# Attention output normalised in channel-major layout during the expert loop, replacing the transposes in the final combine stage

A Trainium2 kernel in raw Bass, reviewed for correctness before it was run.

## The reference

~~~python
import numpy as np
import jax
import jax.numpy as jnp
def _softmax(x, axis=-1):
    return jax.nn.softmax(x, axis=axis)
def _gelu(x):
    return jax.nn.gelu(x, approximate=True)
def _silu(x):
    return jax.nn.silu(x)
def _sigmoid(x):
    return jax.nn.sigmoid(x)
def _layernorm(x, axis=-1, eps=1e-05):
    m = jnp.mean(x, axis=axis, keepdims=True)
    v = jnp.var(x, axis=axis, keepdims=True)
    return (x - m) / jnp.sqrt(v + eps)
def _scatter_add(tgt, idx, src, axis=0):
    return tgt.at[idx].add(src)
def _segment_sum(src, seg, n):
    return jax.ops.segment_sum(src, seg, n)
kernel_name = 'mk_prb_d1_jaxref_r8_d7edf2'
def setup_inputs(seed: int=0):
    np.random.seed(seed)
    _w = jnp.asarray
    def _L0_attn_setup():
        import jax, jax.numpy as jnp
        import numpy as np
        B, S, E, H = (2, 256, 256, 16)
        D = E // H
        NEG = -1e+30
        def alibi_slopes(n_heads):
            return jnp.asarray(2.0 ** (-8.0 * np.arange(1, n_heads + 1) / n_heads), dtype=jnp.float32)
        key = jax.random.key(seed)
        ks = jax.random.split(key, 5)
        sc = 0.02
        return {'x': jax.random.normal(ks[0], (B, S, E), dtype=jnp.float32), 'Wq': jax.random.normal(ks[1], (E, E), dtype=jnp.float32) * sc, 'Wk': jax.random.normal(ks[2], (E, E), dtype=jnp.float32) * sc, 'Wv': jax.random.normal(ks[3], (E, E), dtype=jnp.float32) * sc, 'Wo': jax.random.normal(ks[4], (E, E), dtype=jnp.float32) * sc, 'bo': jnp.zeros((E,), dtype=jnp.float32)}
    _L0_attn_in = _L0_attn_setup()
    def _L0_ffn_setup():
        import jax, jax.numpy as jnp
        import numpy as np
        TOP_K = 2
        key = jax.random.key(seed)
        ks = jax.random.split(key, 4)
        G, S, F, E, H = (4, 256, 256, 8, 256)
        return {'x': jax.random.normal(ks[0], (G, S, F), dtype=jnp.float32), 'router_logits': jax.random.normal(ks[1], (F, E), dtype=jnp.float32) * 0.02, 'gating_einsum': jax.random.normal(ks[2], (E, 2, H, F), dtype=jnp.float32) * 0.02, 'linear': jax.random.normal(ks[3], (E, H, F), dtype=jnp.float32) * 0.02, 'per_expert_scale': jnp.ones((E,), dtype=jnp.float32), 'router_scale': jnp.ones((F,), dtype=jnp.float32)}
    _L0_ffn_in = _L0_ffn_setup()
    _d = {'L0_attn_x': _L0_attn_in['x'], 'L0_attn_Wq': _L0_attn_in['Wq'], 'L0_attn_Wk': _L0_attn_in['Wk'], 'L0_attn_Wv': _L0_attn_in['Wv'], 'L0_attn_Wo': _L0_attn_in['Wo'], 'L0_attn_bo': _L0_attn_in['bo'], 'L0_ffn_router_logits': _L0_ffn_in['router_logits'], 'L0_ffn_gating_einsum': _L0_ffn_in['gating_einsum'], 'L0_ffn_linear': _L0_ffn_in['linear'], 'L0_ffn_per_expert_scale': _L0_ffn_in['per_expert_scale'], 'L0_ffn_router_scale': _L0_ffn_in['router_scale']}
    _x0 = _d['L0_attn_x']
    _d['L0_attn_x'] = jax.random.normal(jax.random.fold_in(jax.random.key(seed), 1), (4, 1024, 256), dtype=_x0.dtype)
    del _x0
    return _d
def reference(L0_attn_x, L0_attn_Wq, L0_attn_Wk, L0_attn_Wv, L0_attn_Wo, L0_attn_bo, L0_ffn_router_logits, L0_ffn_gating_einsum, L0_ffn_linear, L0_ffn_per_expert_scale, L0_ffn_router_scale):
    def _L0_attn_ref(x, Wq, Wk, Wv, Wo, bo):
        import jax, jax.numpy as jnp
        import numpy as np
        B, S, E, H = (2, 256, 256, 16)
        D = E // H
        NEG = -1e+30
        def alibi_slopes(n_heads):
            return jnp.asarray(2.0 ** (-8.0 * np.arange(1, n_heads + 1) / n_heads), dtype=jnp.float32)
        b, s, e = x.shape
        q = (x @ Wq).reshape(b, s, H, D).transpose(0, 2, 1, 3)
        k = (x @ Wk).reshape(b, s, H, D).transpose(0, 2, 1, 3)
        v = (x @ Wv).reshape(b, s, H, D).transpose(0, 2, 1, 3)
        scores = jnp.einsum('bhqd,bhkd->bhqk', q, k)
        i = jnp.arange(s)[:, None]
        j = jnp.arange(s)[None, :]
        causal = j <= i
        scores = jnp.where(causal[None, None], scores, NEG)
        bias = alibi_slopes(H)[:, None, None] * (j - i).astype(jnp.float32)
        scores = scores + bias[None]
        scores = scores / jnp.sqrt(jnp.float32(D))
        w = jax.nn.softmax(scores, axis=-1)
        ctx = jnp.einsum('bhqk,bhkd->bqhd', w, v).reshape(b, s, e)
        return ctx @ Wo + bo
    def _L0_ffn_ref(x, router_logits, gating_einsum, linear, per_expert_scale, router_scale):
        import jax, jax.numpy as jnp
        import numpy as np
        TOP_K = 2
        G, S, F = x.shape
        E = router_logits.shape[-1]
        H = linear.shape[1]
        k = TOP_K
        dtype = x.dtype
        var = jnp.mean(jnp.square(x.astype(jnp.float32)), axis=-1, keepdims=True)
        router_input = x * jax.lax.rsqrt(var + 1e-06).astype(dtype)
        root_size = jax.lax.rsqrt(jnp.array(F, dtype=dtype))
        router_input = router_input * root_size * router_scale.astype(dtype)
        logits = jnp.einsum('gsd,de->gse', router_input, router_logits.astype(dtype))
        logits32 = logits.astype(jnp.float32)
        probs = jax.nn.softmax(logits32, axis=-1)
        _, choices = jax.lax.approx_max_k(logits32, k=k)
        indicator = jax.nn.one_hot(choices, E, dtype=probs.dtype).sum(axis=-2)
        renorm = jnp.sum(indicator * probs, axis=-1, keepdims=True)
        renorm = jnp.where(renorm > 0.0, renorm, 1.0)
        weights = probs / renorm
        x_flat = x.reshape((-1, F))
        batch_size = G * S
        choices_flat = choices.ravel()
        xs_order = choices_flat.argsort()
        xs_reverse_argsort = xs_order.argsort()
        xs_indices = jnp.repeat(jnp.arange(batch_size), k)[xs_order]
        sorted_xs = x_flat[xs_indices, :]
        choices_oh = jax.nn.one_hot(choices, num_classes=E, dtype=jnp.int32)
        tokens_per_expert = jnp.sum(choices_oh, axis=(0, 1, 2))
        combine_weights = (choices_oh.astype(jnp.float32) * jnp.expand_dims(weights, axis=2)).sum(axis=-1).astype(weights.dtype)
        w_gate = jnp.transpose(gating_einsum, (0, 3, 1, 2)).reshape(E, F, 2 * H)
        gate_out = jax.lax.ragged_dot(sorted_xs, w_gate.astype(dtype), group_sizes=tokens_per_expert)
        gate_out = gate_out.reshape(gate_out.shape[0], 2, H)
        activation = jax.nn.gelu(gate_out[:, 0, :]) * gate_out[:, 1, :]
        expert_outputs = jax.lax.ragged_dot(activation, linear.astype(dtype), group_sizes=tokens_per_expert)
        expert_indices = jnp.repeat(jnp.arange(E), tokens_per_expert, total_repeat_length=expert_outputs.shape[0])
        expert_outputs = expert_outputs * per_expert_scale.astype(expert_outputs.dtype)[expert_indices, None]
        out = expert_outputs[xs_reverse_argsort].reshape((G, S, k, -1))
        out = jnp.einsum('blkd,blk->bld', out, combine_weights, preferred_element_type=out.dtype)
        return out
    x = L0_attn_x
    xn = _layernorm(x, axis=-1)
    x = x + _L0_attn_ref(xn, L0_attn_Wq, L0_attn_Wk, L0_attn_Wv, L0_attn_Wo, L0_attn_bo) + _L0_ffn_ref(xn, L0_ffn_router_logits, L0_ffn_gating_einsum, L0_ffn_linear, L0_ffn_per_expert_scale, L0_ffn_router_scale)
    return x
_drawn_inputs = setup_inputs
def setup_inputs(seed=0):
    import zlib
    import numpy as np
    out = dict(_drawn_inputs(seed))
    spreads = {'L0_attn_bo': (0.0, 0.1),
     'L0_ffn_per_expert_scale': (1.0, 0.6),
     'L0_ffn_router_scale': (1.0, 0.6)}
    factors = {'L0_attn_Wq': 8.0,
     'L0_attn_Wk': 8.0,
     'L0_attn_Wv': 3.573,
     'L0_attn_Wo': 3.581,
     'L0_ffn_router_logits': 5.078,
     'L0_ffn_gating_einsum': 4.379,
     'L0_ffn_linear': 4.382}
    for name, (base, spread) in spreads.items():
        noise = np.random.default_rng([zlib.crc32(name.encode()), seed]).standard_normal(out[name].shape)
        drawn = base * np.exp(spread * noise) if base else spread * noise
        out[name] = jnp.asarray(drawn.astype(out[name].dtype))
    for name, factor in factors.items():
        out[name] = (out[name] * factor).astype(out[name].dtype)
    return out
~~~

## The kernel before

This version passed the check below.

Parts that the change does not touch are left out, as marked.

~~~python
from contextlib import ExitStack
import concourse.bass as bass
from concourse import mybir
import math
import numpy as np
P = 128
F32 = mybir.dt.float32
BF16 = mybir.dt.bfloat16
I32 = mybir.dt.int32
U32 = mybir.dt.uint32
U16 = mybir.dt.uint16
ALU = mybir.AluOpType
ACT = mybir.ActivationFunctionType
AX_X = mybir.AxisListType.X
ds = bass.ds
B, S, D = 4, 1024, 256
NH, HD = 16, 16
TOK = B * S
NT = TOK // P
DH = D // P
NQ = NH // 4
NE, HID = 8, 256
CH = 512
NC = TOK // CH
XR = 4
NST = (2 * TOK + NE * (P - 1)) // P
LN_EPS, RMS_EPS = 1e-5, 1e-6
NEG = -1e30
KT = S // P
Q_PART = [0, 1, 2, 0, 1, 0]
K_PART = [0, 0, 0, 1, 1, 2]
R_ALIBI = 6 * HD
R_MAX = R_ALIBI + 6
ROWS = R_MAX + 3
VW = HD + 1
SCALE = float(HD) ** -0.5
UNITS = [
# ... lines 38 to 47 left out
NU = len(UNITS)
LOW_LAST, HIGH_FIRST = (2, 0), (2, 1)
DIAG = [[c for c, kt, q0, _ in u if q0 == kt * P] for u in UNITS]
MASKED = [sum(map(len, DIAG[:u])) for u in range(NU + 1)]
# ... lines 52 to 60 left out
PV = [pv_pieces(u) for u in range(NU)]
PRING = 3
SRING = 3
RR = 8
AHEAD = 6
FIRST_ROWS = (B * NQ - 1, 5)
PAIRS = 2 * NU
PV_AT = [[] for _ in range(PAIRS)]
# ... lines 69 to 71 left out
PV_LAST = [[], []] + PV_AT[:-3] + [PV_AT[-3] + PV_AT[-2] + PV_AT[-1]]
ITEMS = []
# ... lines 74 to 77 left out
NI = len(ITEMS) + 1
LEAD = 8
# ... lines 80 to 84 left out
PAIR_ITEMS = pair_items()
assert len(PAIR_ITEMS) == PAIRS and sum(map(len, PAIR_ITEMS)) == NI
COUNTS = "counts"
COUNT_AT = (1, 10)
SOFTMAX_AT = (1, 5)
MAP_FROM = 5
MAP_UNITS = (6, 7, 8, 9)
# ... lines 92 to 97 left out
ITEM_NO = item_orders()
EARLY = {(4, place): (0, k) for k, place in enumerate((1, 2, 3, 4, 6))}
EARLY |= {(5 + i, place): (0, 5 + 6 * i + k) for i in range(2) for k, place in enumerate((1, 2, 3, 4, 6, 7))}
EARLY |= {(7, 1): (0, 17)} | {(7, 2 + k): (1, k) for k in range(LEAD)}
N_EARLY = NI - 1 + LEAD
ROWS_AT = {(2, q): (0, (2 * q, 2 * q + 1)) for q in range(3)} | {(4 + k, 1): (1, (2 * k, 2 * k + 1)) for k in range(3)}
assert [ITEM_NO[item] for _, item in sorted(EARLY.items())] == list(range(N_EARLY))
ALONE = ITEM_NO[EARLY[7, 5]]
# ... lines 106 to 117 left out
SCORE_SEQ, SCORE_AT = score_slots()
# ... lines 119 to 130 left out
SCORE_BUF, SCORE_WAS = score_buffers()
T_UNIT, T_HEAD = next((n, h) for (_, n, h), after in zip(SCORE_SEQ[1:], SCORE_SEQ[2:]) if after == ("T", 1))
def head_buffers(nc, ctx, stacks):
    sem = lambda name: ctx.enter_context(nc.semaphore(name))
# ... lines 135 to 140 left out
STACK_DMAS = 2 * len(Q_PART)
def load_rows(sp, scratch, heads, b, hq, products):
    parts_of = scratch["qk"][hq]
    for r in products:
        for side, dst, part in ((0, heads["qs"][hq], Q_PART[r]), (1, heads["ks"][hq], K_PART[r])):
            src = parts_of[part, 4 * HD * side:4 * HD * (side + 1), S * b:S * (b + 1)]
            sp.dma_start(dst[HD * r:HD * (r + 1), :, :], src.rearrange("(h d) t -> d h t", d=HD)).then_inc(heads["stack_in"][hq], 16)
def load_quad(sp, scratch, heads, b, hq):
    load_rows(sp, scratch, heads, b, hq, range(len(Q_PART)))
class Room:
# ... lines 151 to 160 left out
def project(nc, ctx, ins, scratch, keep, heads, ahead):
    sem = lambda name: ctx.enter_context(nc.semaphore(name))
# ... lines 163 to 208 left out
    RING = 2
# ... lines 210 to 214 left out
    def on_sync(sp):
# ... lines 216 to 243 left out
        sp.wait_ge(unused_set, 2)
        sp.dma_start(scratch["map"].rearrange("(p s) c -> p (s c)", p=P), unused[:, :, :].rearrange("p s c -> p (s c)")).then_inc(map_stored, 16)
        sp.dma_start(keep["escale"][:, :], ins["expert_scale"].partition_broadcast(P)).then_inc(map_stored, 16)
        for q in range(NQ):
            sp.dma_start(heads["qs"][q][R_ALIBI:R_MAX, :, :], ins["c_q"][q]).then_inc(heads["const_in"], 16)
            sp.dma_start(heads["ks"][q][R_ALIBI:ROWS, :, :], ins["c_k"]).then_inc(heads["const_in"], 16)
        for c in range(NC):
            stores(c, c % 2, c + XR < NC)
    def on_gpsimd(pool):
        pool.sem_inc(p3_ready, RING)
        pool.memset(ident[:, :], 0.0).then_inc(pool_step, 1)
        pool.memset(mhalf[:, :], -0.5).then_inc(const_set, 1)
        pool.wait_ge(pool_step, 1)
        pool.affine_select(out=ident[:, :], in_=ident[:, :], compare_op=ALU.not_equal, fill=1.0,
                           base=0, pattern=[[-1, P]], channel_multiplier=1).then_inc(const_set, 1)
        for v in vals:
            pool.memset(v.rearrange("p t q h w -> p (t q h) w")[:, :, HD:VW], 1.0).then_inc(ones_set, 1)
        pool.wait_ge(const_set, 2)
        STEPS = 5
        def rstds(c, par):
# ... lines 264 to 269 left out
            pool.wait_ge(rstd_ready, c + 1)
            pool.tensor_tensor(rsq[:, par], rstd[:, par], rstd[:, par], ALU.mult).then_inc(pool_step, 1)
            pool.wait_ge(pool_step, k + 2)
            pool.tensor_tensor(msq[:, par], rsq[:, par], mv[:, par, :, 1], ALU.mult).then_inc(pool_step, 1)
            pool.wait_ge(pool_step, k + 3)
            pool.tensor_scalar(msqe[:, par], msq[:, par], RMS_EPS, None, ALU.add).then_inc(pool_step, 1)
# ... lines 276 to 278 left out
            if c >= 2:
                pool.wait_ge(v_taken, 4 * (c - 1) + RING)
            pool.tensor_scalar(rscaled[:, par], rms[:, par], float(D) ** -0.5, None, ALU.mult).then_inc(rms_ready, 1)
        pool.iota(unused[:, :, 0], pattern=[[0, NST]], base=0, channel_multiplier=1).then_inc(unused_set, 1)
        pool.iota(unused[:, :, 1], pattern=[[1, NST]], base=2 * TOK, channel_multiplier=NST).then_inc(unused_set, 1)
        for c in range(2):
            rstds(c, c)
# ... lines 286 to 299 left out
        pool.iota(early["rank_of"], pattern=[[-1, NE]], base=NE, channel_multiplier=0, allow_small_or_imprecise_dtypes=True).then_inc(mask_set, 1)
        pool.iota(early["tile_no"], pattern=[[1, NST], [0, NE]], base=0, channel_multiplier=0, allow_small_or_imprecise_dtypes=True).then_inc(mask_set, 1)
        pool.memset(early["reset"], 1.0).then_inc(mask_set, 1)
        pool.memset(early["ones"], 1.0).then_inc(mask_set, 1)
# ... lines 304 to 312 left out
    def on_vector(dve):
# ... lines 314 to 326 left out
        def statistics(c, par):
# ... lines 328 to 337 left out
            last.then_inc(mv_ready, 1)
        def normalise(c, par, i):
            dve.wait_ge(mv_ready, c + 1)
            dve.wait_ge(rstd_ready, c + 1)
# ... lines 342 to 366 left out
    def on_scalar(act):
        act.sem_inc(v_taken, RING)
        def evacuate(c, par, dh):
            act.wait_ge(tp_ready, 2 * c + 1 + dh)
            act.activation(xT[:, par, dh], tpsum[:, dh], ACT.Copy).then_inc((xT0_ready, xT1_ready)[dh], 1)
        def first_part(c, q):
            act.wait_ge(qk_ready, 4 * c + q + 1)
            act.wait_ge(parts_stored[q], 16 * (c + 1))
            act.activation(parts[:, q, 0], qkpsum[:, q % 2], ACT.Copy).then_inc(p1_ready, 1)
        def second_part(c, q):
            act.wait_ge(rest_ready, 4 * c + q + 1 + RING)
            act.activation(parts[:, q, 1], rest[:, q % 2], ACT.Copy).then_inc(p2_ready, 1)
        for dh in range(DH):
            evacuate(0, 0, dh)
        act.wait_ge(ones_set, B)
        def body(c, par, nxt, i):
# ... lines 383 to 394 left out
            for t in range(4):
# ... lines 396 to 398 left out
                act.activation(keep["logits"][:, 4 * c + t, :],
                               vpsum[t % 2][:, D:D + NE], ACT.Copy, scale=rscaled[:, par, t:t + 1]).then_inc(v_taken, 1)
        chunks(act, body)
    def on_tensor(pe):
# ... lines 403 to 412 left out
        def early(c, place):
            if (c, place) in EARLY:
                t, k = EARLY[c, place]
                if ITEM_NO[t, k] == 0:
                    pe.wait_ge(heads["const_in"], 16 * 2 * NQ)
                ahead["products"](pe, t, 0, t, k)
        def body(c, par, nxt, i):
# ... lines 420 to 445 left out
    return {"sync": on_sync, "gpsimd": on_gpsimd, "scalar": on_scalar, "vector": on_vector, "tensor": on_tensor}, stored
def gather_rows(pool, scratch, keep, s):
    pool.indirect_dma_start(keep["rows"][:, s % RR], None, scratch["xn"],
                            bass.IndirectOffsetOnAxis(ap=keep["places"][:, s, 0:1].bitcast(U32), axis=0)).then_inc(keep["rows_in"][s % RR], 16)
def attend(nc, ctx, ins, scratch, keep, heads, stored):
    sb = lambda name, shape, dt=F32: ctx.enter_context(nc.sbuf_tensor(name, shape, dt))
    sem = lambda name: ctx.enter_context(nc.semaphore(name))
# ... lines 453 to 498 left out
    RING = 2
# ... lines 500 to 513 left out
    def split_maxima(pool, t):
        top = maxima[:, t % 2].rearrange("p h q -> p (h q)")
        wait_apart(pool, m_taken, ITEM_NO[t, NI - 2] + 1 + RING)
        if t == 0:
            pool.tensor_scalar(ident_b[:, :], keep["ident"][:, :], 1.0, None, ALU.mult).then_inc(ident_set, 1)
        else:
            pool.wait_ge(t_ready, t)
        pool.tensor_scalar(msplit[:, 0], top, -1.0, None, ALU.mult).then_inc(max_step, 1)
        pool.wait_ge(max_step, 4 * t + 1)
        pool.tensor_tensor(mrest[:, :], top, msplit[:, 0], ALU.add).then_inc(max_step, 1)
        pool.wait_ge(max_step, 4 * t + 2)
        pool.tensor_scalar(msplit[:, 1], mrest[:, :], -1.0, None, ALU.mult).then_inc(max_step, 1)
        pool.wait_ge(max_step, 4 * t + 3)
        pool.tensor_tensor(mrest[:, :], mrest[:, :], msplit[:, 1], ALU.add).then_inc(max_step, 1)
        pool.wait_ge(max_step, 4 * t + 4)
        pool.tensor_scalar(msplit[:, 2], mrest[:, :], -1.0, None, ALU.mult).then_inc(max_split, 1)
    def max_item(dve, t, hq, k):
        n = ITEM_NO[t, k]
# ... lines 532 to 540 left out
        last.then_inc(m_taken, 1)
    def turned(act, t):
        act.wait_ge(t_ready, t + 1)
        act.activation(mparts[:, t % 2, :], score_bank(("T", t))[0:12 * KT, 0:P], ACT.Copy).then_inc(t_taken, 1)
    def score_buffer(pe, *user):
        was = SCORE_WAS[user]
# ... lines 547 to 554 left out
    def products(pe, t, b, hq, k):
# ... lines 556 to 563 left out
        if k == 0:
            pe.wait_ge(stack_in[hq], 16 * STACK_DMAS * (b + 1))
        pe.wait_ge(m_taken, n + 2 if n < ALONE else n + 1)
        if n == ALONE:
            pe.wait_ge(t_taken, 1)
# ... lines 569 to 581 left out
    def on_sync(sp):
# ... lines 583 to 588 left out
        def body(t, b, hq, has):
# ... lines 590 to 600 left out
            if t == B * NQ - 2:
                sp.wait_ge(entries_out, 16 * 2 * NT)
                sp.dma_start(keep["places"][:, :, :].rearrange("p s c -> p (s c)"), scratch["map"].rearrange("(p s) c -> p (s c)", p=P)).then_inc(keep["places_in"], 16)
            if t == MAP_FROM:
                sp.wait_ge(routed, 1)
# ... lines 606 to 808 left out
    def on_scalar(act):
# ... lines 810 to 812 left out
        def exp(n, u, h):
            m = 4 * n + h
            act.wait_ge(s_ready, m + 1)
            if h == 0:
                act.wait_ge(pv_done, n + 1)
            act.activation(probs[:, u % PRING, h], score_bank(("S", n, h)), ACT.Exp, scale=SCALE).then_inc(exp_done, 1)
        for h in range(4):
            exp(0, 0, h)
        exp(1, 1, 0)
        def body(t, b, hq, has):
            for j in range(1, NU + 1):
# ... lines 824 to 827 left out
                if j < NU or has(1):
                    for h in range(1 if j == 1 else 0, 4):
# ... lines 830 to 832 left out
                        if (j, h) == (3 if has(1) else 4, 2):
                            if t == 0:
                                project_over(act)
                            act.wait_ge(low_done, t + 1)
                            act.activation(keep["ctxT"][:, ds(t, 1), 0:CH].rearrange("p a c -> p (a c)"), cpsum[:, :], ACT.Copy).then_inc(ctx_taken, 1)
            if has(1):
                exp(NU * t + NU + 1, 1, 0)
            if not has(1):
                stored["first_xT"](act)
            act.wait_ge(pv_done, NU * t + NU + PRING)
            act.activation(keep["ctxT"][:, ds(t, 1), CH:S].rearrange("p a c -> p (a c)"), cpsum[:, :], ACT.Copy).then_inc(ctx_taken, 1)
        steps(act, body)
    def on_tensor(pe):
# ... lines 846 to 856 left out
        def scores(n, hq, u, h):
# ... lines 858 to 861 left out
            last.then_inc(s_ready, 1)
        def weighted(t, b, hq, u, half):
            n = NU * t + u
            pieces, needs = PV[u][half]
            if half == 0:
                pe.wait_ge(exp_done, 4 * n + 4 + SRING)
            if (u, half) == (0, 0):
                pe.wait_ge(ctx_taken, 2 * t + 1)
                pe.wait_ge(cleared, 1)
            if (u, half) == HIGH_FIRST:
                pe.wait_ge(ctx_taken, 2 * t + 2)
            if needs:
                pe.wait_ge(masked, MASKED[NU] * t + MASKED[u] + needs)
# ... lines 875 to 889 left out
        def body(t, b, hq, has):
            for p in range(PAIRS):
# ... lines 892 to 894 left out
                for h in (2 * (p % 2), 2 * (p % 2) + 1):
# ... lines 896 to 899 left out
                    if h % 2 == 0:
                        if (t, p) == COUNT_AT:
                            count_item()
                        for ahead, k in PAIR_ITEMS[p]:
                            if has(ahead):
                                products(pe, t + ahead, *quad(b, hq, ahead), k)
                for u0, half in PV_AT[p] if has(1) else PV_LAST[p]:
                    if not has(1) and (u0, half) == (NU - 1, 0):
                        stored["first_rows"](pe)
                    weighted(t, b, hq, u0, half)
        steps(pe, body)
    ahead = {"RING": RING, "m_taken": m_taken, "maxima_rows": maxima_rows, "split_maxima": split_maxima, "max_item": max_item, "turned": turned, "products": products,
             "junk": junk, "pv_done": pv_done, "ctx_taken": ctx_taken, "routed": routed}
    return {"sync": on_sync, "gpsimd": on_gpsimd, "scalar": on_scalar, "vector": on_vector, "tensor": on_tensor}, ahead
def experts(nc, ctx, ins, scratch, keep, last_weights, attention):
    sem = lambda name: ctx.enter_context(nc.semaphore(name))
    first_probs = Room(keep["probs"][:, 0].rearrange("p h c -> p (h c)"))
    w_gu = keep["w_gu"]
    w_down, rows, y, places = keep["w_down"], keep["rows"], keep["y"], keep["places"]
    w_in, rows_in = keep["w_down_in"], keep["rows_in"]
    xT = first_probs([P, 2, DH, P])
    gate = first_probs([P, 2, HID])
    hT = first_probs([P, 2, DH, P])
    w_now = [a.rearrange("p (a c) -> p a c", a=DH) for a in (keep["mask"][:, :], attention["junk"][:, :, :].rearrange("p a s -> p (a s)").bitcast(F32))]
    tp, gu, yp = keep["spsum"], keep["gu"], keep["yp"]
    y_out = [sem(f"y_out{i}") for i in range(RR)]
    y_free, passed = sem("y_free"), sem("passed4")
    tp_ready, xT_ready = sem("tps_ready"), sem("xTs_ready")
    gu_ready, gate_ready, hT_ready, w_ready = sem("gu_ready"), sem("gate_ready"), sem("hT_ready"), sem("w_now_ready")
    yp_ready, y_ready = sem("yp_ready"), sem("y_ready")
    done = {"y_out": y_out, "xT_ready": xT_ready, "hT_ready": hT_ready, "y_ready": y_ready, "yp_ready": yp_ready, "w_ready": w_ready, "tp": tp, "gu": gu, "ctx_taken": attention["ctx_taken"]}
    def on_sync(sp):
        sp.sem_inc(y_free, RR)
        sp.wait_ge(attention["pv_done"], PRING + NU * B * NQ)
        sp.dma_start(last_weights["w_o"][:, :, :], ins["w_o"]).then_inc(last_weights["in"], 16)
        sp.dma_start(last_weights["bias"][:, :], ins["bo"].partition_broadcast(P)).then_inc(last_weights["in"], 16)
        x_rows = ins["x"].rearrange("(g p) d -> p g d", p=P)
        for g in range(0, NT, KT):
            sp.dma_start(last_weights["x"][:, g:g + KT], x_rows[:, g:g + KT, :]).then_inc(last_weights["x_in"], 16)
    def on_gpsimd(pool):
        def gather(s):
            if s >= RR:
                pool.wait_ge(tp_ready, s - RR + 1)
            gather_rows(pool, scratch, keep, s)
        def scatter(s):
            pool.wait_ge(y_ready, s + 1)
            pool.indirect_dma_start(scratch["y"], bass.IndirectOffsetOnAxis(ap=places[:, s, 1:2].bitcast(U32), axis=0),
                                    y[:, s % RR], None).then_inc(y_out[s % RR], 16)
        def landed(s):
            pool.wait_ge(y_out[s % RR], 16 * (s // RR + 1))
            pool.sem_inc(y_free, 1)
        for s in range(NST):
            if s >= RR - 1:
                landed(s - RR + 1)
            scatter(s)
            if s + AHEAD < NST:
                gather(s + AHEAD)
    def xT_copy(act, s):
        act.wait_ge(tp_ready, s + 1)
        act.activation(xT[:, s % 2].rearrange("p a t -> p (a t)"), tp[:, s % 2, 0:D], ACT.Copy).then_inc(xT_ready, 1)
    def rows_T(pe, s):
        pe.wait_ge(rows_in[s % RR], 16 * (s // RR + 1))
        for dh in range(DH):
            last = pe.transpose(tp[:, s % 2, dh * P:(dh + 1) * P], rows[:, s % RR, dh * P:(dh + 1) * P], keep["ident"][:, :])
        last.then_inc(tp_ready, 1)
    def first_rows(pe):
        for s in range(2):
            rows_T(pe, s)
    def first_xT(act):
        for s in range(2):
            xT_copy(act, s)
    done["first_rows"], done["first_xT"] = first_rows, first_xT
    def on_scalar(act):
        def gelu(s):
            act.wait_ge(gu_ready, s + 1)
            act.activation(gate[:, s % 2], gu[:, s % 2, 0:HID], ACT.Gelu_apprx_tanh).then_inc(gate_ready, 1)
        def store(s):
            act.wait_ge(yp_ready, s + 1)
            act.wait_ge(y_free, s + 1)
            act.activation(y[:, s % RR], yp[:, s % 2, 0:D], ACT.Copy).then_inc(y_ready, 1)
        for s in range(NST):
            gelu(s)
            if s + 2 < NST:
                xT_copy(act, s + 2)
            if s >= 1:
                store(s - 1)
        store(NST - 1)
    def on_vector(dve):
        def weights(s):
            e = dve.value_load(keep["tile_expert"][0:1, s:s + 1], min_val=0, max_val=NE - 1)
            dve.tensor_copy(w_now[s % 2].rearrange("p a c -> p (a c)"), w_gu[:, ds(e * DH, DH)].rearrange("p a c -> p (a c)")).then_inc(w_ready, 1)
        dve.wait_ge(keep["w_gu_in"], 16 * NE)
        dve.wait_ge(attention["routed"], 1)
        dve.wait_ge(attention["m_taken"], max(ITEM_NO.values()) + 1 + attention["RING"])
        weights(0)
        weights(1)
        for s in range(NST):
            dve.wait_ge(gate_ready, s + 1)
            dve.tensor_tensor(hT[:, s % 2].rearrange("p a t -> p (a t)"), gu[:, s % 2, HID:2 * HID], gate[:, s % 2], ALU.mult).then_inc(hT_ready, 1)
            if s + 2 < NST:
                weights(s + 2)
    def on_tensor(pe):
        def expert_of(s):
            return pe.value_load(keep["tile_expert"][0:1, s:s + 1], min_val=0, max_val=NE - 1)
        def gate_up(s):
            pe.wait_ge(xT_ready, s + 1)
            pe.wait_ge(w_ready, s + 1)
            for c in range(2 * HID // P):
                for dh in range(DH):
                    last = pe.matmul(gu[:, s % 2, P * c:P * (c + 1)], w_now[s % 2][:, dh, P * c:P * (c + 1)],
                                     xT[:, s % 2, dh], start=dh == 0, stop=dh == DH - 1)
            last.then_inc(gu_ready, 1)
        def down(s, e):
            pe.wait_ge(hT_ready, s + 1)
            if s >= 2:
                pe.wait_ge(y_ready, s - 1)
            for dh in range(DH):
                last = pe.matmul(yp[:, s % 2, 0:D], hT[:, s % 2, dh], w_down[:, ds(e * DH + dh, 1)].rearrange("p a c -> p (a c)"),
                                 start=dh == 0, stop=dh == DH - 1)
            last.then_inc(yp_ready, 1)
        pe.wait_ge(attention["routed"], 1)
        going = expert_of(0)
        for s in range(NST):
            gate_up(s)
            if s + 2 < NST:
                rows_T(pe, s + 2)
            if s == 1:
                pe.wait_ge(w_in, 16 * NE)
            if s >= 1:
                down(s - 1, going)
                going = expert_of(s)
        down(NST - 1, going)
    return {"sync": on_sync, "gpsimd": on_gpsimd, "scalar": on_scalar, "vector": on_vector, "tensor": on_tensor}, done
def combine(nc, ctx, ins, scratch, keep, last_weights, before, out):
    done_w = Room(keep["w_gu"][:, :, :].rearrange("p e h -> p (e h)"))
    done_stacks = Room(keep["stacks"][:, 0:2].rearrange("p i s h t -> p (i s h t)").bitcast(F32))
    sem = lambda name: ctx.enter_context(nc.semaphore(name))
    NP = NT // 2
    YR = 4
    LAG = 2
    AR = LAG + 2
    LOADS = 3
    w_o, bias, w_in = last_weights["w_o"], last_weights["bias"], last_weights["in"]
    xr, x_in = last_weights["x"], last_weights["x_in"]
    wts = done_w([P, YR, 2, 2])
    inv = done_w([P, 2, NH])
    ctxn = done_w([P, 2, NH, HD])
    ctxnT = done_w([P, 2, 2, D])
    yk = done_w([P, YR, 2, 2, D])
    yw = done_stacks([P, 2, 2, 2, D])
    y01 = done_stacks([P, 2, 2, D])
    xb = done_stacks([P, 2, 2, D])
    acc = done_stacks([P, AR, 2, D])
    done = done_stacks([P, 2, 2, D])
    sumsT = keep["sumsT"]
    backT, proj = before["tp"], before["gu"]
    loaded = [sem(f"loaded{i}") for i in range(YR)]
    out_done = [sem(f"out_done{i}") for i in range(2)]
    sumsT_ready, inv_ready, norm_ready = sem("sumsT_ready"), sem("inv_ready"), sem("norm_ready")
    backT_ready, ctxnT_ready, proj_ready = sem("backT_ready"), sem("ctxnT_ready"), sem("proj_ready")
    xb_ready, yw_ready, y01_ready = sem("xb_ready"), sem("yw_ready"), sem("y01_ready")
    acc_ready, pair_done, passed = sem("acc_ready"), sem("pair_done"), sem("passed5")
    y_rows = [scratch["y"][k * TOK:(k + 1) * TOK].rearrange("(g p) d -> p g d", p=P) for k in range(2)]
    out_rows = out.rearrange("(g p) d -> p g d", p=P)
    flat = lambda a: a.rearrange("p t d -> p (t d)")
    def on_sync(sp):
        def load(n):
            if n >= YR:
                sp.wait_ge(yw_ready, n - YR + 1)
            for k in range(2):
                sp.dma_start(yk[:, n % YR, k], y_rows[k][:, 2 * n:2 * n + 2, :]).then_inc(loaded[n % YR], 16)
            sp.dma_start(wts[:, n % YR], keep["weight"][:, :, 2 * n:2 * n + 2]).then_inc(loaded[n % YR], 16)
        for m in range(RR):
            sp.wait_ge(before["y_out"][m], 16 * len(range(m, NST, RR)))
        sp.wait_ge(before["w_ready"], NST)
        for n in range(YR):
            load(n)
        for n in range(NP):
            if n + YR < NP:
                load(n + YR)
            sp.wait_ge(pair_done, n + 1)
            sp.dma_start(out_rows[:, 2 * n:2 * n + 2, :], done[:, n % 2]).then_inc(out_done[n % 2], 16)
        for i in range(2):
            sp.wait_ge(out_done[i], 16 * (NP // 2))
    def on_gpsimd(pool):
        pool.wait_ge(w_in, 32)
        pool.wait_ge(x_in, 16 * (NT // KT))
        pool.wait_ge(before["yp_ready"], NST)
        def with_bias(n):
            if n >= 2:
                pool.wait_ge(acc_ready, n - 1)
            pool.tensor_tensor(xb[:, n % 2], xr[:, 2 * n:2 * n + 2, :], bias[:, :].rearrange("p (a d) -> p a d", a=1).to_broadcast([P, 2, D]), ALU.add).then_inc(xb_ready, 1)
        def both_rows(n):
            pool.wait_ge(yw_ready, n + 1)
            if n >= 2:
                pool.wait_ge(pair_done, n - 1)
            pool.tensor_tensor(flat(y01[:, n % 2]), flat(yw[:, n % 2, 0]), flat(yw[:, n % 2, 1]), ALU.add).then_inc(y01_ready, 1)
        for n in range(NP + LAG):
            if n < NP:
                with_bias(n)
            if n >= LAG:
                both_rows(n - LAG)
    def on_tensor(pe):
        pe.wait_ge(w_in, 32)
        pe.wait_ge(before["ctx_taken"], 1 + 2 * B * NQ)
        def turn(n):
            b, p = n // (KT // 2), n % (KT // 2)
            if n > 0:
                pe.wait_ge(norm_ready, n)
            for t in range(2):
                for q in range(NQ):
                    last = pe.transpose(sumsT[:, t, P * q:P * (q + 1)], keep["ctxT"][:, NQ * b + q, P * (2 * p + t):P * (2 * p + t + 1)], keep["ident"][:, :])
            last.then_inc(sumsT_ready, 1)
        def turn_back(n):
            pe.wait_ge(norm_ready, n + 1)
            for t in range(2):
                for dh in range(DH):
                    last = pe.transpose(backT[:, n % 2, D * t + P * dh:D * t + P * (dh + 1)],
                                        ctxn[:, t].rearrange("p h w -> p (h w)")[:, P * dh:P * (dh + 1)], keep["ident"][:, :])
            last.then_inc(backT_ready, 1)
        def project_pair(n):
            pe.wait_ge(ctxnT_ready, n + 1)
            if n >= 2:
                pe.wait_ge(acc_ready, n - 1)
            for t in range(2):
                for dh in range(DH):
                    last = pe.matmul(proj[:, n % 2, D * t:D * (t + 1)], ctxnT[:, n % 2, t, P * dh:P * (dh + 1)], w_o[:, dh],
                                     start=dh == 0, stop=dh == DH - 1)
            last.then_inc(proj_ready, 1)
        turn(0)
        pe.wait_ge(before["xT_ready"], NST)
        pe.wait_ge(before["hT_ready"], NST)
        for n in range(NP):
            turn_back(n)
            if n + 1 < NP:
                turn(n + 1)
            if n > 0:
                project_pair(n - 1)
        project_pair(NP - 1)
    def on_scalar(act):
        def turned(n):
            act.wait_ge(backT_ready, n + 1)
            if n >= 2:
                act.wait_ge(proj_ready, n - 1)
            act.activation(flat(ctxnT[:, n % 2]), backT[:, n % 2], ACT.Copy).then_inc(ctxnT_ready, 1)
        def weighted_rows(n):
            act.wait_ge(loaded[n % YR], 16 * LOADS * (n // YR + 1))
            if n >= 2:
                act.wait_ge(y01_ready, n - 1)
            for k in range(2):
                for t in range(2):
                    last = act.activation(yw[:, n % 2, k, t], yk[:, n % YR, k, t], ACT.Copy, scale=wts[:, n % YR, k, t:t + 1])
            last.then_inc(yw_ready, 1)
        for n in range(NP + LAG):
            if n < NP:
                turned(n)
            if n >= LAG:
                weighted_rows(n - LAG)
    def on_vector(dve):
        dve.wait_ge(w_in, 32)
        def normalise(n):
            dve.wait_ge(sumsT_ready, n + 1)
            heads = sumsT[:, :, :].rearrange("p t (h w) -> p t h w", w=32)
            for t in range(2):
                dve.reciprocal(inv[:, t], heads[:, t, :, HD]).then_inc(inv_ready, 1)
            if n > 0:
                dve.wait_ge(backT_ready, n)
            dve.wait_ge(inv_ready, 2 * n + 2)
            for t in range(2):
                last = dve.tensor_tensor(ctxn[:, t], heads[:, t, :, 0:HD],
                                         inv[:, t].rearrange("p (h a) -> p h a", a=1).to_broadcast([P, NH, HD]), ALU.mult)
            last.then_inc(norm_ready, 1)
        def total_up(n):
            dve.wait_ge(proj_ready, n + 1)
            dve.wait_ge(xb_ready, n + 1)
            if n >= AR:
                dve.wait_ge(pair_done, n - AR + 1)
            dve.tensor_tensor(flat(acc[:, n % AR]), proj[:, n % 2], flat(xb[:, n % 2]), ALU.add).then_inc(acc_ready, 1)
        def with_rows(n):
            dve.wait_ge(acc_ready, n + 1)
            dve.wait_ge(y01_ready, n + 1)
            if n >= 2:
                dve.wait_ge(out_done[n % 2], 16 * (n // 2))
            dve.tensor_tensor(flat(done[:, n % 2]), flat(y01[:, n % 2]), flat(acc[:, n % AR]), ALU.add).then_inc(pair_done, 1)
        normalise(0)
        for n in range(NP):
            if n + 1 < NP:
                normalise(n + 1)
            if n > 0:
                total_up(n - 1)
            if n > LAG:
                with_rows(n - 1 - LAG)
        total_up(NP - 1)
        for n in range(NP - 1 - LAG, NP):
            with_rows(n)
    return {"sync": on_sync, "gpsimd": on_gpsimd, "scalar": on_scalar, "vector": on_vector, "tensor": on_tensor}
def build(nc, ins, out):
    with ExitStack() as ctx:
        sb = lambda name, shape, dt=F32: ctx.enter_context(nc.sbuf_tensor(name, shape, dt))
        keep = {
            "ident": sb("ident", [P, P]),
            "mhalf": sb("mhalf", [P, NT]),
            "mask": sb("mask", [P, S]),
            "logits": sb("logits", [P, NT, NE]),
            "weight": sb("weight", [P, 2, NT]),
            "slot": sb("slot", [P, 2, NT], I32),
            "entries": sb("entries", [P, 2, NT, 2], I32),
            "tile_expert": sb("tile_expert", [1, NST], I32),
            "places": sb("places", [P, NST, 2], I32),
            "escale": sb("escale", [P, NE]),
            "w_gu": sb("w_gu", [P, NE * DH, 2 * HID]),
            "ctxT": sb("ctxT", [P, B * NQ, S]),
            "stacks": sb("stacks", [P, NQ, 2, 4, S], BF16),
            "w_down_in": ctx.enter_context(nc.semaphore("w_down_in")),
            "rows_in": [ctx.enter_context(nc.semaphore(f"rows_in{i}")) for i in range(RR)],
            "places_in": ctx.enter_context(nc.semaphore("places_in")),
            "w_gu_in": ctx.enter_context(nc.semaphore("w_gu_in")),
        }
        scratch = {
            "xn": nc.dram_tensor("xn_rows", [TOK, D], F32).ap(),
            "qk": nc.dram_tensor("qk_parts", [NQ, 3, P, TOK], BF16).ap(),
            "map": nc.dram_tensor("slot_map", [NST * P, 2], I32).ap(),
            "y": nc.dram_tensor("expert_rows", [2 * TOK + NST * P, D], F32).ap(),
        }
        room = keep["w_gu_room"] = Room(keep["w_gu"][:, :, :].rearrange("p e h -> p (e h)"))
        keep["route"] = {"rank_of": room([P, NE]), "tile_no": room([1, NST, NE]), "reset": room([P, NE, NT]),
                         "ones": room([P, P], BF16), "tri": room([P, P], BF16)}
        words = lambda a: a.rearrange("p i s h t -> p (i s h t)").bitcast(F32)
        done_stacks = Room(words(keep["stacks"][:, 0:2]))
        keep["w_down"] = done_stacks([P, NE * DH, D])
        keep["rows"] = done_stacks([P, RR, D])
        keep["y"] = done_stacks([P, RR, D])
        heads = head_buffers(nc, ctx, keep["stacks"])
        keep["probs"] = sb("probs", [P, PRING, 4, CH])
        last_vals = sb("last_vals", [P, KT, NQ, 4, VW])
        keep["vals"] = [Room(keep["ctxT"][:, NQ * (b + 1):NQ * (b + 2) - 1].rearrange("p t s -> p (t s)"))([P, KT, NQ, 4, VW]) for b in range(B - 1)]
        keep["vals"].append(last_vals[:, :, :, :, :])
        keep["x_in"] = Room(keep["w_gu"][:, NE * DH // 2:].rearrange("p e h -> p (e h)"))([P, XR, 4, D])
        banks = ctx.enter_context(nc.psum_tensor("banks", [P, 8, CH], F32))
        keep["mpsum"] = banks[:, 0:4].rearrange("p (a b) c -> p a (b c)", a=2)
        keep["spsum"], keep["cpsum"] = banks[:, 4:7], banks[:, 7]
        keep["gu"], keep["yp"], keep["sumsT"] = banks[:, 0:2], banks[:, 2:4], banks[:, 6:8]
        second_probs = Room(keep["probs"][:, 1].rearrange("p h c -> p (h c)"))
        last_weights = {"w_o": second_probs([P, DH, D]), "bias": second_probs([P, D]), "x": words(keep["stacks"][:, 2:4]).rearrange("p (t d) -> p t d", d=D),
                        "in": ctx.enter_context(nc.semaphore("wo_in")), "x_in": ctx.enter_context(nc.semaphore("x_rows_in"))}
        stored = {}
        attention, ahead = attend(nc, ctx, ins, scratch, keep, heads, stored)
        projection, done = project(nc, ctx, ins, scratch, keep, heads, ahead)
        stored.update(done)
        tiles, done = experts(nc, ctx, ins, scratch, keep, last_weights, ahead)
        stored.update(first_rows=done["first_rows"], first_xT=done["first_xT"])
        last = combine(nc, ctx, ins, scratch, keep, last_weights, done, out)
        block = ctx.enter_context(nc.Block())
        @block.sync
        def _(sp):
            projection["sync"](sp)
            attention["sync"](sp)
            tiles["sync"](sp)
            last["sync"](sp)
        @block.gpsimd
        def _(pool):
            projection["gpsimd"](pool)
            attention["gpsimd"](pool)
            tiles["gpsimd"](pool)
            last["gpsimd"](pool)
        @block.scalar
        def _(act):
            projection["scalar"](act)
            attention["scalar"](act)
            tiles["scalar"](act)
            last["scalar"](act)
# ... lines 1271 to 1300 left out
def kernel(L0_attn_x, L0_attn_Wq, L0_attn_Wk, L0_attn_Wv, L0_attn_Wo, L0_attn_bo, L0_ffn_router_logits,
# ... lines 1302 to 1326 left out
    for name, a in arrays.items():
        ap = nc.dram_tensor(name, a.shape, mybir.dt.from_np(a.dtype), kind="ExternalInput").ap()
        ins[name[3:]] = ap.bitcast(BF16) if a.dtype == np.uint16 else ap
    out = nc.dram_tensor("out", (TOK, D), F32, kind="ExternalOutput").ap()
# ... lines 1331 to 1334 left out
~~~

## The change

The final stage used to transpose each attention context tile, divide by the softmax sums, transpose back and then project. The change moves the division under the expert loop. SP stores the per-head sums to a DRAM scratch, reads them back broadcast over 16 partitions per head, and closes the 32-row head strips up into dense 128-channel tiles, while the vector engine takes reciprocals and multiplies between expert steps 14 and 45. The combine stage can then feed those tiles straight to the `w_o` matmul, with no PE transposes and no scalar copies.

~~~diff
--- before.py
+++ after.py
@@ -921,22 +921,57 @@
     gate = first_probs([P, 2, HID])
     hT = first_probs([P, 2, DH, P])
     w_now = [a.rearrange("p (a c) -> p a c", a=DH) for a in (keep["mask"][:, :], attention["junk"][:, :, :].rearrange("p a s -> p (a s)").bitcast(F32))]
     tp, gu, yp = keep["spsum"], keep["gu"], keep["yp"]
+    in_last_vals = Room(keep["vals"][B - 1].rearrange("p t q h w -> p (t q h w)"))
+    over = [in_last_vals([P, S]) for _ in range(2)]
+    third_probs = Room(keep["probs"][:, 2].rearrange("p h c -> p (h c)"))
+    sums = [third_probs([P, S])] + [keep["ctxT"][:, 2 * m] for m in range(2 * B - 1)]
+    sums_out, sums_in, over_in, over_set, sums_set = sem("sums_out"), sem("sums_in"), sem("over_in"), sem("over_set"), sem("sums_set")
+    HALVES = 4
+    FIRST_SUMS = 14
     y_out = [sem(f"y_out{i}") for i in range(RR)]
     y_free, passed = sem("y_free"), sem("passed4")
     tp_ready, xT_ready = sem("tps_ready"), sem("xTs_ready")
     gu_ready, gate_ready, hT_ready, w_ready = sem("gu_ready"), sem("gate_ready"), sem("hT_ready"), sem("w_now_ready")
     yp_ready, y_ready = sem("yp_ready"), sem("y_ready")
-    done = {"y_out": y_out, "xT_ready": xT_ready, "hT_ready": hT_ready, "y_ready": y_ready, "yp_ready": yp_ready, "w_ready": w_ready, "tp": tp, "gu": gu, "ctx_taken": attention["ctx_taken"]}
+    done = {"y_out": y_out, "xT_ready": xT_ready, "hT_ready": hT_ready, "y_ready": y_ready, "yp_ready": yp_ready, "w_ready": w_ready, "tp": tp, "gu": gu, "sums": sums, "sums_set": sums_set}
     def on_sync(sp):
         sp.sem_inc(y_free, RR)
         sp.wait_ge(attention["pv_done"], PRING + NU * B * NQ)
         sp.dma_start(last_weights["w_o"][:, :, :], ins["w_o"]).then_inc(last_weights["in"], 16)
         sp.dma_start(last_weights["bias"][:, :], ins["bo"].partition_broadcast(P)).then_inc(last_weights["in"], 16)
         x_rows = ins["x"].rearrange("(g p) d -> p g d", p=P)
         for g in range(0, NT, KT):
             sp.dma_start(last_weights["x"][:, g:g + KT], x_rows[:, g:g + KT, :]).then_inc(last_weights["x_in"], 16)
+        sp.wait_ge(attention["ctx_taken"], 1 + 2 * B * NQ)
+        for b in range(B):
+            for h in range(4):
+                sp.dma_start(scratch["sums"][b].rearrange("(q h) t -> h q t", h=4)[h:h + 1],
+                             keep["ctxT"][32 * h + HD:32 * h + HD + 1, NQ * b:NQ * (b + 1), :]).then_inc(sums_out, 16)
+        sp.wait_ge(sums_out, 16 * 4 * B)
+        for m in range(2 * B):
+            close_up(sp, m)
+    def close_up(sp, m):
+        b, dh = m // 2, m % 2
+        if m >= 2:
+            sp.wait_ge(sums_set, 2 * (m - 1))
+        heads = scratch["sums"][b][8 * dh:8 * (dh + 1)].rearrange("(g a) t -> g a t", a=1).to_broadcast([8, HD, S])
+        sp.dma_start(over[m % 2], heads).then_inc(over_in, 16)
+        if m >= 1:
+            sp.wait_ge(sums_in, 16 * 8 * m)
+        for g in range(8):
+            sp.dma_start(sums[m][HD * g:HD * (g + 1), :], keep["ctxT"][32 * (g % 4):32 * (g % 4) + HD, 2 * m + g // 4, :]).then_inc(sums_in, 16)
+    def normalise(dve, k):
+        m, j = k // HALVES, k % HALVES
+        half = slice(CH * (j % 2), CH * (j % 2 + 1))
+        if j < 2:
+            dve.wait_ge(over_in, 16 * (m + 1))
+            dve.reciprocal(over[m % 2][:, half], over[m % 2][:, half]).then_inc(over_set, 1)
+        else:
+            dve.wait_ge(sums_in, 16 * 8 * (m + 1))
+            dve.wait_ge(over_set, 2 * m + 2)
+            dve.tensor_tensor(sums[m][:, half], sums[m][:, half], over[m % 2][:, half], ALU.mult).then_inc(sums_set, 1)
     def on_gpsimd(pool):
         def gather(s):
             if s >= RR:
                 pool.wait_ge(tp_ready, s - RR + 1)
@@ -997,8 +1032,10 @@
             dve.wait_ge(gate_ready, s + 1)
             dve.tensor_tensor(hT[:, s % 2].rearrange("p a t -> p (a t)"), gu[:, s % 2, HID:2 * HID], gate[:, s % 2], ALU.mult).then_inc(hT_ready, 1)
             if s + 2 < NST:
                 weights(s + 2)
+            if 0 <= s - FIRST_SUMS < HALVES * 2 * B:
+                normalise(dve, s - FIRST_SUMS)
     def on_tensor(pe):
         def expert_of(s):
             return pe.value_load(keep["tile_expert"][0:1, s:s + 1], min_val=0, max_val=NE - 1)
         def gate_up(s):
@@ -1041,23 +1078,18 @@
     LOADS = 3
     w_o, bias, w_in = last_weights["w_o"], last_weights["bias"], last_weights["in"]
     xr, x_in = last_weights["x"], last_weights["x_in"]
     wts = done_w([P, YR, 2, 2])
-    inv = done_w([P, 2, NH])
-    ctxn = done_w([P, 2, NH, HD])
-    ctxnT = done_w([P, 2, 2, D])
     yk = done_w([P, YR, 2, 2, D])
     yw = done_stacks([P, 2, 2, 2, D])
     y01 = done_stacks([P, 2, 2, D])
     xb = done_stacks([P, 2, 2, D])
     acc = done_stacks([P, AR, 2, D])
     done = done_stacks([P, 2, 2, D])
-    sumsT = keep["sumsT"]
-    backT, proj = before["tp"], before["gu"]
+    proj, sums = before["gu"], before["sums"]
     loaded = [sem(f"loaded{i}") for i in range(YR)]
     out_done = [sem(f"out_done{i}") for i in range(2)]
-    sumsT_ready, inv_ready, norm_ready = sem("sumsT_ready"), sem("inv_ready"), sem("norm_ready")
-    backT_ready, ctxnT_ready, proj_ready = sem("backT_ready"), sem("ctxnT_ready"), sem("proj_ready")
+    proj_ready = sem("proj_ready")
     xb_ready, yw_ready, y01_ready = sem("xb_ready"), sem("yw_ready"), sem("y01_ready")
     acc_ready, pair_done, passed = sem("acc_ready"), sem("pair_done"), sem("passed5")
     y_rows = [scratch["y"][k * TOK:(k + 1) * TOK].rearrange("(g p) d -> p g d", p=P) for k in range(2)]
     out_rows = out.rearrange("(g p) d -> p g d", p=P)
@@ -1100,76 +1132,34 @@
             if n >= LAG:
                 both_rows(n - LAG)
     def on_tensor(pe):
         pe.wait_ge(w_in, 32)
-        pe.wait_ge(before["ctx_taken"], 1 + 2 * B * NQ)
-        def turn(n):
+        pe.wait_ge(before["hT_ready"], NST)
+        pe.wait_ge(before["sums_set"], 2 * 2 * B)
+        def project_pair(n):
             b, p = n // (KT // 2), n % (KT // 2)
-            if n > 0:
-                pe.wait_ge(norm_ready, n)
-            for t in range(2):
-                for q in range(NQ):
-                    last = pe.transpose(sumsT[:, t, P * q:P * (q + 1)], keep["ctxT"][:, NQ * b + q, P * (2 * p + t):P * (2 * p + t + 1)], keep["ident"][:, :])
-            last.then_inc(sumsT_ready, 1)
-        def turn_back(n):
-            pe.wait_ge(norm_ready, n + 1)
-            for t in range(2):
-                for dh in range(DH):
-                    last = pe.transpose(backT[:, n % 2, D * t + P * dh:D * t + P * (dh + 1)],
-                                        ctxn[:, t].rearrange("p h w -> p (h w)")[:, P * dh:P * (dh + 1)], keep["ident"][:, :])
-            last.then_inc(backT_ready, 1)
-        def project_pair(n):
-            pe.wait_ge(ctxnT_ready, n + 1)
             if n >= 2:
                 pe.wait_ge(acc_ready, n - 1)
             for t in range(2):
                 for dh in range(DH):
-                    last = pe.matmul(proj[:, n % 2, D * t:D * (t + 1)], ctxnT[:, n % 2, t, P * dh:P * (dh + 1)], w_o[:, dh],
+                    last = pe.matmul(proj[:, n % 2, D * t:D * (t + 1)], sums[2 * b + dh][:, P * (2 * p + t):P * (2 * p + t + 1)], w_o[:, dh],
                                      start=dh == 0, stop=dh == DH - 1)
             last.then_inc(proj_ready, 1)
-        turn(0)
-        pe.wait_ge(before["xT_ready"], NST)
-        pe.wait_ge(before["hT_ready"], NST)
         for n in range(NP):
-            turn_back(n)
-            if n + 1 < NP:
-                turn(n + 1)
-            if n > 0:
-                project_pair(n - 1)
-        project_pair(NP - 1)
+            project_pair(n)
     def on_scalar(act):
-        def turned(n):
-            act.wait_ge(backT_ready, n + 1)
-            if n >= 2:
-                act.wait_ge(proj_ready, n - 1)
-            act.activation(flat(ctxnT[:, n % 2]), backT[:, n % 2], ACT.Copy).then_inc(ctxnT_ready, 1)
         def weighted_rows(n):
             act.wait_ge(loaded[n % YR], 16 * LOADS * (n // YR + 1))
             if n >= 2:
                 act.wait_ge(y01_ready, n - 1)
             for k in range(2):
                 for t in range(2):
                     last = act.activation(yw[:, n % 2, k, t], yk[:, n % YR, k, t], ACT.Copy, scale=wts[:, n % YR, k, t:t + 1])
             last.then_inc(yw_ready, 1)
-        for n in range(NP + LAG):
-            if n < NP:
-                turned(n)
-            if n >= LAG:
-                weighted_rows(n - LAG)
+        for n in range(NP):
+            weighted_rows(n)
     def on_vector(dve):
         dve.wait_ge(w_in, 32)
-        def normalise(n):
-            dve.wait_ge(sumsT_ready, n + 1)
-            heads = sumsT[:, :, :].rearrange("p t (h w) -> p t h w", w=32)
-            for t in range(2):
-                dve.reciprocal(inv[:, t], heads[:, t, :, HD]).then_inc(inv_ready, 1)
-            if n > 0:
-                dve.wait_ge(backT_ready, n)
-            dve.wait_ge(inv_ready, 2 * n + 2)
-            for t in range(2):
-                last = dve.tensor_tensor(ctxn[:, t], heads[:, t, :, 0:HD],
-                                         inv[:, t].rearrange("p (h a) -> p h a", a=1).to_broadcast([P, NH, HD]), ALU.mult)
-            last.then_inc(norm_ready, 1)
         def total_up(n):
             dve.wait_ge(proj_ready, n + 1)
             dve.wait_ge(xb_ready, n + 1)
             if n >= AR:
@@ -1180,19 +1170,13 @@
             dve.wait_ge(y01_ready, n + 1)
             if n >= 2:
                 dve.wait_ge(out_done[n % 2], 16 * (n // 2))
             dve.tensor_tensor(flat(done[:, n % 2]), flat(y01[:, n % 2]), flat(acc[:, n % AR]), ALU.add).then_inc(pair_done, 1)
-        normalise(0)
-        for n in range(NP):
-            if n + 1 < NP:
-                normalise(n + 1)
-            if n > 0:
-                total_up(n - 1)
-            if n > LAG:
-                with_rows(n - 1 - LAG)
-        total_up(NP - 1)
-        for n in range(NP - 1 - LAG, NP):
-            with_rows(n)
+        for n in range(NP + LAG):
+            if n < NP:
+                total_up(n)
+            if n >= LAG:
+                with_rows(n - LAG)
     return {"sync": on_sync, "gpsimd": on_gpsimd, "scalar": on_scalar, "vector": on_vector, "tensor": on_tensor}
 def build(nc, ins, out):
     with ExitStack() as ctx:
         sb = lambda name, shape, dt=F32: ctx.enter_context(nc.sbuf_tensor(name, shape, dt))
@@ -1218,8 +1202,9 @@
         scratch = {
             "xn": nc.dram_tensor("xn_rows", [TOK, D], F32).ap(),
             "qk": nc.dram_tensor("qk_parts", [NQ, 3, P, TOK], BF16).ap(),
             "map": nc.dram_tensor("slot_map", [NST * P, 2], I32).ap(),
+            "sums": nc.dram_tensor("head_sums", [B, NH, S], F32).ap(),
             "y": nc.dram_tensor("expert_rows", [2 * TOK + NST * P, D], F32).ap(),
         }
         room = keep["w_gu_room"] = Room(keep["w_gu"][:, :, :].rearrange("p e h -> p (e h)"))
         keep["route"] = {"rank_of": room([P, NE]), "tile_no": room([1, NST, NE]), "reset": room([P, NE, NT]),
@@ -1237,9 +1222,9 @@
         keep["x_in"] = Room(keep["w_gu"][:, NE * DH // 2:].rearrange("p e h -> p (e h)"))([P, XR, 4, D])
         banks = ctx.enter_context(nc.psum_tensor("banks", [P, 8, CH], F32))
         keep["mpsum"] = banks[:, 0:4].rearrange("p (a b) c -> p a (b c)", a=2)
         keep["spsum"], keep["cpsum"] = banks[:, 4:7], banks[:, 7]
-        keep["gu"], keep["yp"], keep["sumsT"] = banks[:, 0:2], banks[:, 2:4], banks[:, 6:8]
+        keep["gu"], keep["yp"] = banks[:, 0:2], banks[:, 2:4]
         second_probs = Room(keep["probs"][:, 1].rearrange("p h c -> p (h c)"))
         last_weights = {"w_o": second_probs([P, DH, D]), "bias": second_probs([P, D]), "x": words(keep["stacks"][:, 2:4]).rearrange("p (t d) -> p t d", d=D),
                         "in": ctx.enter_context(nc.semaphore("wo_in")), "x_in": ctx.enter_context(nc.semaphore("x_rows_in"))}
         stored = {}
~~~

## The check

The check is the build for the chip, then a run in the instruction-level simulator with its race detector on. The run must end, and the outputs must be finite and agree with the reference within bounds. The ways it can end:

A. it passes
B. a data race: two accesses to the same memory (SBUF, PSUM or DRAM) that nothing orders, a PSUM bank conflict among them
C. a semaphore race: a wait that different increments can meet, or an increment or clear that is not ordered with a wait and can change what the wait sees
D. deadlock or hang: instructions wait on each other for ever, whether the build finds the cycle, the simulator stops, or the run times out
E. NaN or inf turns up in an output or on the way
F. wrong values: finite, but they differ from the reference by more than the check allows
G. a read of memory that was never written or still holds another tile's data, or an access out of bounds
H. the build refuses the kernel: no space, an operand or instruction that the hardware rules do not allow, or a check of the builder such as low-precision accumulation
I. the chip stops the program with an error

## The review, before the run

**Layout.** `close_up(m)` has b = m // 2 and dh = m % 2. It reads slot `2 * m + g // 4` = 4b + 2dh + g//4 at strip `32 * (g % 4)`, which is head 8dh + g. It writes that to rows 16g..16g+15. `heads` takes the sums of heads 8dh..8dh+7, 16 copies each, so `over` has the same row order. `sums[2 * b + dh]` against `w_o[:, dh]` is the contraction the old `ctxnT` gave. Safe.

**Room.** `last_vals` holds 8·4·4·17 = 2176 words and the two `over` tiles need 2048. `probs[:, 2]` holds 2048 and `sums[0]` needs 1024. Five semaphores are added and five removed. Safe.

**First reuse of those buffers.** SP has passed `pv_done` at its total and `ctx_taken` at 1 + 32. PE reads of `last_vals` and `probs`, and the scalar writes of `ctxT`, are therefore finished. Safe.

**`scratch["sums"]`.** 16 stores cover every (b, head). `sp.wait_ge(sums_out, 16 * 4 * B)` waits for all 256 increments before any readback. Safe.

**`sums[m]` in `ctxT`.** For m ≥ 1 it is slot 2(m-1), last read by `close_up(m - 1)`. `sp.wait_ge(sums_in, 16 * 8 * m)` comes when exactly 8m such DMAs have been issued, so it proves all of them landed. The vector wait at `16 * 8 * (m + 1)` is exact too, because the next eight are issued only after that same count. Safe.

**`over` reuse.** `close_up(m)` waits `sums_set` ≥ 2(m-1), which means both multiplies of m-2 are done. Safe as a WAR.

**`over_in`: the place that deserves the least trust.** It is one semaphore for two buffers. For m = 0, SP issues `sp.dma_start(over[m % 2], heads).then_inc(over_in, 16)` and then eight `sums_in` DMAs. For m = 1 the guard `if m >= 2` is skipped, so the second `over` DMA goes out with no wait on the first. The `sums_in` wait comes only afterwards.

Both DMAs can be in flight, and DVE's `dve.wait_ge(over_in, 16 * (m + 1))` for m = 0 asks for 16. Either DMA's increments, or a mixture, can meet it.

It recurs for every later m. Issuing DMA m+1 needs `sums_set` ≥ 2m, which proves only that `over` DMA m-1 was consumed, not DMA m. The Trainium skill's page "DMA: Bandwidth & Descriptors" says completion is not FIFO per issuing engine and asks for one semaphore per in-flight slot.

Elsewhere the kernel follows that: `loaded[n % YR]`, `out_done[n % 2]`, `rows_in[s % RR]` and `y_out[s % RR]`. At step 14 both loads have probably landed, so values would be right, but a detector judges the order, not the timing.

**Shape of that DMA.** The destination is [128, 1024] and the source [8, 16, 1024]. The element order agrees, but the other visible DMAs match shapes. A strict builder could refuse this one.

**Vector counts.** NST = 71; k = s - 14 covers 0..31, so `over_set` and `sums_set` both reach 16. PE waits `2 * 2 * B` = 16. No cycle: DVE for m needs `close_up(m)`, which needs only normalise(m-2).

**Combine.** `proj` reuses banks 0 and 1 after `hT_ready` at NST, which also covers gelu's reads through `gate_ready`. Dropping the `xT_ready` wait is harmless, since `tp` is no longer reused and `gate_up` already waits for it. `yw` overlays `w_down`; the scalar engine's `store(NST - 1)` has waited for the last `down`. `acc` overlays `rows` behind `proj_ready`. `done` overlays `y` behind `y01_ready`, which reaches back to the `y_out` waits. `total_up(n)` needs `pair_done` ≥ n-3 and n-2 are already issued. Pool and DVE with LAG 2 do not block each other.

**Numerics.** The division becomes the same reciprocal and multiply in fp32, applied before the projection as before. Every element read has been written.

Chances: A 0.27, B 0.09, C 0.51, D 0.02, E 0.01, F 0.02, G 0.02, H 0.05, I 0.01.

Forecast: C

## The result

The version failed with a semaphore race.

~~~text
SemaphoreRace: DVE (I-6894) waits for semaphore $179 over_in >= 16, which can be met by SP (I-455) (incremented it to 16) and also by SP (I-464) (incremented it to 32): on hardware the wait may pass after either.
~~~

## The repair

A later version passed the same check. Against the failing version:

~~~diff
--- before.py
+++ after.py
@@ -920,19 +920,20 @@
     xT = first_probs([P, 2, DH, P])
     gate = first_probs([P, 2, HID])
     hT = first_probs([P, 2, DH, P])
     w_now = [a.rearrange("p (a c) -> p a c", a=DH) for a in (keep["mask"][:, :], attention["junk"][:, :, :].rearrange("p a s -> p (a s)").bitcast(F32))]
     tp, gu, yp = keep["spsum"], keep["gu"], keep["yp"]
     in_last_vals = Room(keep["vals"][B - 1].rearrange("p t q h w -> p (t q h w)"))
     over = [in_last_vals([P, S]) for _ in range(2)]
     third_probs = Room(keep["probs"][:, 2].rearrange("p h c -> p (h c)"))
     sums = [third_probs([P, S])] + [keep["ctxT"][:, 2 * m] for m in range(2 * B - 1)]
-    sums_out, sums_in, over_in, over_set, sums_set = sem("sums_out"), sem("sums_in"), sem("over_in"), sem("over_set"), sem("sums_set")
+    sums_out, sums_in, over_set, sums_set = sem("sums_out"), sem("sums_in"), sem("over_set"), sem("sums_set")
+    over_in = [sem(f"over_in{i}") for i in range(2)]
     HALVES = 4
     FIRST_SUMS = 14
     y_out = [sem(f"y_out{i}") for i in range(RR)]
     y_free, passed = sem("y_free"), sem("passed4")
     tp_ready, xT_ready = sem("tps_ready"), sem("xTs_ready")
     gu_ready, gate_ready, hT_ready, w_ready = sem("gu_ready"), sem("gate_ready"), sem("hT_ready"), sem("w_now_ready")
     yp_ready, y_ready = sem("yp_ready"), sem("y_ready")
     done = {"y_out": y_out, "xT_ready": xT_ready, "hT_ready": hT_ready, "y_ready": y_ready, "yp_ready": yp_ready, "w_ready": w_ready, "tp": tp, "gu": gu, "sums": sums, "sums_set": sums_set}
     def on_sync(sp):
@@ -950,28 +951,28 @@
                              keep["ctxT"][32 * h + HD:32 * h + HD + 1, NQ * b:NQ * (b + 1), :]).then_inc(sums_out, 16)
         sp.wait_ge(sums_out, 16 * 4 * B)
         for m in range(2 * B):
             close_up(sp, m)
     def close_up(sp, m):
         b, dh = m // 2, m % 2
         if m >= 2:
             sp.wait_ge(sums_set, 2 * (m - 1))
         heads = scratch["sums"][b][8 * dh:8 * (dh + 1)].rearrange("(g a) t -> g a t", a=1).to_broadcast([8, HD, S])
-        sp.dma_start(over[m % 2], heads).then_inc(over_in, 16)
+        sp.dma_start(over[m % 2], heads).then_inc(over_in[m % 2], 16)
         if m >= 1:
             sp.wait_ge(sums_in, 16 * 8 * m)
         for g in range(8):
             sp.dma_start(sums[m][HD * g:HD * (g + 1), :], keep["ctxT"][32 * (g % 4):32 * (g % 4) + HD, 2 * m + g // 4, :]).then_inc(sums_in, 16)
     def normalise(dve, k):
         m, j = k // HALVES, k % HALVES
         half = slice(CH * (j % 2), CH * (j % 2 + 1))
         if j < 2:
-            dve.wait_ge(over_in, 16 * (m + 1))
+            dve.wait_ge(over_in[m % 2], 16 * (m // 2 + 1))
             dve.reciprocal(over[m % 2][:, half], over[m % 2][:, half]).then_inc(over_set, 1)
         else:
             dve.wait_ge(sums_in, 16 * 8 * (m + 1))
             dve.wait_ge(over_set, 2 * m + 2)
             dve.tensor_tensor(sums[m][:, half], sums[m][:, half], over[m % 2][:, half], ALU.mult).then_inc(sums_set, 1)
     def on_gpsimd(pool):
         def gather(s):
             if s >= RR:
                 pool.wait_ge(tp_ready, s - RR + 1)
~~~

## Why

**The fault.** One semaphore, `over_in`, counts the loads of two buffers, and two of those loads can be in flight together. The lines are `sp.dma_start(over[m % 2], heads).then_inc(over_in, 16)` in `close_up` and `dve.wait_ge(over_in, 16 * (m + 1))` in `normalise`.

**How the message arises.** The order on SP, in code order from the first trip:

1. `close_up` for m = 0 skips both guards, `if m >= 2` and `if m >= 1`. It issues the `over[0]` load, then eight `sums_in` DMAs.
2. `close_up` for m = 1 also skips `if m >= 2`. It issues the `over[1]` load at once. Its wait `sp.wait_ge(sums_in, 16 * 8 * m)` stands after that load, and it counts a different semaphore.

The tool's numbers fit this. I-455 is the m = 0 load, the eight row DMAs take the next eight numbers, and I-464 is the m = 1 load. They bring the count to 16 and 32 in the simulator's order.

On DVE, a wait for 16 on this semaphore exists only for m = 0. Nothing between the two loads waits for the first to finish. The value 16 can therefore come from the first load, from the second, or from a mixture. That is the report: the wait "can be met by" either. DVE could then start the reciprocal on `over[0]` on the strength of the load of `over[1]`.

By the code the same gap remains for later trips up to m = 6. Load m + 1 is issued after `sums_set` reaches 2m, which shows that tile m - 1 is finished and says nothing about load m. Trip m = 7 has no load after it. The tool reported only m = 0.

**Why `sums_in` is different.** It too is one semaphore over many DMAs. SP, however, waits for exactly the count already issued before it issues the next eight. Each threshold can then be reached only when every DMA up to it has landed. The repaired version keeps these lines unchanged and passes.

**The repair.** `over_in` becomes a list of two semaphores. The load increments `over_in[m % 2]`, and DVE waits for `16 * (m // 2 + 1)` on the same one. All three edits are needed, and the diff holds nothing else.

On one of these semaphores the load after m is m + 2. SP issues it only after `sums_set` reaches 2(m + 1), which the second multiply of tile m supplies. That multiply follows DVE's wait on load m in DVE's own program. At most one load per semaphore is then in flight, and each wait stands before the next increment.

This is a cure. The wait now proves that the buffer about to be read has landed.

**What is not settled.** The wait for 16 is written for both j = 0 and j = 1 of m = 0, and the message does not say which one I-6894 is. Waiting on SP for `16 * m` of `over_in` before each load should also close the gap with a single semaphore, at the price of serial loads; not run.

## On a chip

Yes, it could: by the Trainium skill's page "DMA: Bandwidth & Descriptors", two in-flight DMAs sharing one semaphore can pass a wait before the first has landed (stale reads were seen on trn2), and an HWDGE copy that uses fewer than 16 engines has the missing increments posted at once. If these loads run on 8 engines, as outer sizes 128 and 8 suggest, issuing both would reach 16 with no data landed, and the reciprocal could take stale words and spoil a tile of attention output. Since DVE first waits at expert step 14, the first two loads may usually have landed by then; no chip run is shown.

## The review in hindsight

The forecast was right and named the cause. The deciding step was asking, for m = 1, what stands before the second load: "the guard `if m >= 2` is skipped, so the second `over` DMA goes out with no wait on the first." Setting that beside the threshold of 16 for m = 0 gave the reported pair of increments.

The contrast with `sums_in`, whose wait precedes the next issue at the exact count, rightly cleared the other shared semaphore.

Two small flaws remain. "It recurs for every later m" goes one too far, because m = 7 has no following load. The doubt over the [128, 1024] against [8, 16, 1024] DMA was not borne out: the repaired version keeps that DMA's shapes and passes.

## What to carry to other kernels

When a change loads into alternating buffers, check whether their DMAs share one semaphore, and list what the issuer waits for between one load and the next. A guard such as `if m >= 2` that protects buffer reuse can leave two loads in flight, and then a running count on one semaphore no longer says which load has landed. Two remedies to look at are a semaphore and a count per slot, as in the repair, or an issuer that waits for the exact count so far before the next issue, as `sums_in` does. With the first, check also that the next load into a slot is issued after the wait on the last one has passed, as the `sums_set` guard ensures here.
